# A change to a kernel

A Trainium2 kernel in Tile. Each change is traced through the code before it is run; then its result is given, and at the end why.

## The kernel

This version passes the check below. Parts that the changes do not touch are left out, as marked.

~~~python
from contextlib import ExitStack
from functools import partial
import concourse.bass as bass
import concourse.tile as tile
from concourse import mybir
from concourse.masks import make_identity
from concourse._compat import with_exitstack
F32 = mybir.dt.float32
AF = mybir.ActivationFunctionType
ALU = mybir.AluOpType
AX = mybir.AxisListType
PSUM = bass.MemoryType.PSUM
DRAM = bass.MemoryType.DRAM
P = 128
L = 512
NL = L // P
DM = 256
NM = DM // P
DI = 512
ND = DI // P
NS = 16
DTR = 16
XB, XC = 32, 64
XW = XC + NS
KW = 4
NE = 16
SL = 64
NSL = NE * SL
NSC = NSL // P
FF = 512
# ... lines 31 to 36 stand in the diff
    mv = pool.tile([P, k, 2], F32, tag=f"{tag}_mv", name=f"{tag}_mv")
    rs = pool.tile([P, k], F32, tag=f"{tag}_rs", name=f"{tag}_rs")
    for i in range(k):
        nc.vector.bn_stats(st[:, i, :], src[:, i, :])
        nc.vector.bn_aggr(mv[:, i, :], st[:, i, :])
    nc.gpsimd.tensor_scalar(rs, mv[:, :, 1], EPS, None, ALU.add)
    nc.gpsimd.tensor_tensor(rs, rs, neghalf[:, :k], ALU.pow)
    return mv, rs
def seq_layers(tc, ident, neghalf, a, out):
    nc = tc.nc
    nb = a["x"].shape[0]
    with ExitStack() as ctx:
        drams = ctx.enter_context(tc.tile_pool(name="drams", bufs=1, space=DRAM))
        x1_dram = drams.tile([nb, L, DM], F32, name="x1_dram")
        x2_dram = drams.tile([nb, NM, P, L], F32, name="x2_dram")
        s_dram = drams.tile([nb, NM, P, NSL], F32, name="s_dram")
        e_dram = drams.tile([NE, nb * SL, DM], F32, name="e_dram")
        const = ctx.enter_context(tc.tile_pool(name="m_const", bufs=1))
        p1 = ctx.enter_context(tc.tile_pool(name="m_p1", bufs=1))
        p2 = ctx.enter_context(tc.tile_pool(name="m_p2", bufs=2))
        p3 = ctx.enter_context(tc.tile_pool(name="m_p3", bufs=3))
        dram = ctx.enter_context(tc.tile_pool(name="m_dram", bufs=3, space=DRAM))
        ps = ctx.enter_context(tc.tile_pool(name="m_ps", bufs=3, space=PSUM))
# ... lines 60 to 65 stand in the diff
            count[0] += 1
            if tail and count[0] % 8 >= 3:
                return tail[0].tile([P, 512], F32, tag="tps", name=name)
            return ps.tile([P, 512], F32, tag="mps", name=name)
        def load_x(b):
            xt = p2.tile([P, NL, DM], F32, tag="x", name=f"x_{b}")
# ... lines 72 to 84 stand in the diff
            return t
        side = []
        for s, m in (("f", ""), ("b", "_b")):
            w = {}
            w["cw"] = const.tile([P, ND, KW], F32, name=f"cw_{s}")
            nc.sync.dma_start(w["cw"], a[f"conv{m}_w"].rearrange("(c p) o j -> p c (o j)", p=P))
            w["cb"] = channels(a[f"conv{m}_b"], f"cb_{s}")
            w["xT"] = const.tile([P, ND, XW], F32, name=f"xpT_{s}")
            src = a[f"x_proj{m}T"].rearrange("(c p) e -> p c e", p=P)
            nc.gpsimd.memset(w["xT"], 0.0)
# ... lines 95 to 100 stand in the diff
            w["A"] = const.tile([P, ND, NS], F32, name=f"A_{s}")
            nc.sync.dma_start(w["A"], a[f"A{m}_log"].rearrange("(c p) n -> p c n", p=P))
            nc.scalar.activation(w["A"], w["A"], AF.Exp)
            nc.vector.tensor_scalar(w["A"], w["A"], -1.0, None, ALU.mult)
            w["Ah"] = const.tile([P, ND, NS], F32, name=f"Ah_{s}")
            nc.vector.tensor_scalar(w["Ah"], w["A"], 0.5, None, ALU.mult)
            d = channels(a[f"D{m}"], f"D_{s}")
            w["diagD"] = const.tile([P, ND, P], F32, name=f"diagD_{s}")
            for c in range(ND):
# ... lines 110 to 192 stand in the diff
                pz = bank(f"pz_{q}")
                nc.tensor.matmul(
# ... lines 195 to 204 stand in the diff
                if r == 0:
                    edge, o, i = slice(L - 1, L), rr[:, 0 : L - 1][:, ::-1], slice(1, L)
                    ins = [t[:, i][:, ::-1] for t in (dt, pz)]
                else:
# ... lines 209 to 243 stand in the diff
                    dt, rr, du = v[c]
                    db = p3.tile([P, 2, L], F32, tag="db", name=f"db_{q}_{c}")
                    nc.gpsimd.tensor_tensor(db, du.unsqueeze(1).to_broadcast([P, 2, L]), bs, ALU.mult)
                    hg = p3.tile([P, 2, L], F32, tag="hg", name=f"hg_{q}_{c}", bufs=4)
                    for j in range(2):
                        s = slice(n + j, n + j + 1)
                        h = ps_h.tile([P, L], F32, tag="h", name=f"h_{q}_{c}_{j}")
                        nc.scalar.activation(h, dt, AF.Exp, scale=w["A"][:, c, s])
                        th = p3.tile([P, L], F32, tag="th", name=f"th_{q}_{c}_{j}")
                        nc.scalar.activation(th, rr, AF.Tanh, bias=LN_1E12 / 2, scale=w["Ah"][:, c, s])
                        if r == 0:
                            nc.vector.tensor_tensor_scan(h, h, db[:, j, :], 0.0, ALU.mult, ALU.add)
                        else:
                            nc.vector.tensor_tensor_scan(
                                h[:, ::-1], h[:, ::-1], db[:, j, ::-1], 0.0, ALU.mult, ALU.add
# ... lines 259 to 298 stand in the diff
        def moe_setup():
            sg, sb = channels(a["slot_g"], "slot_g"), channels(a["slot_b"], "slot_b")
            scale = const.tile([P, 1], F32, name="scale")
# ... lines 302 to 348 stand in the diff
                    for c in range(ND):
                        nc.tensor.matmul(
                            po[:, i * DM : (i + 1) * DM],
                            y[:, c, lc * P : (lc + 1) * P],
                            outT[:, c, :],
# ... lines 354 to 428 stand in the diff
            for ep in range(lo, hi):
                e0 = 2 * ep
                needs += [("Wg", e0), ("Wg", e0 + 1)]
                for e in (e0, e0 + 1):
                    needs += [("Wu", e), ("Wd", e)]
            got, used = {}, [0]
            def prefetch():
                while len(got) < min(used[0] + 3, len(needs)):
                    key, e = needs[len(got)]
                    t = p2.tile([P, 4 * DM], F32, tag="W", name=f"{key}_{g}_{e}", bufs=3)
                    src = a[key][e]
                    k = src.shape[0] // P
                    t = t.rearrange("p (k f) -> p k f", k=k)
                    nc.sync.dma_start(t, src.rearrange("(k p) f -> p k f", p=P))
                    got[key, e] = t
            def load_slots(ep):
                st = p1.tile([P, NM, 2, 2 * SL], F32, tag="st", name=f"st_{g}_{ep}")
                for k in range(NM):
                    nc.sync.dma_start(
                        st[:, k, :, :],
# ... lines 449 to 460 stand in the diff
                    for fc in range(NF):
                        for k in range(NM):
                            nc.tensor.matmul(
                                pg[:, fc * P : (fc + 1) * P],
                                got["Wg", e][:, k, fc * P : (fc + 1) * P],
                                st[:, k, :, j * SL : (j + 1) * SL],
# ... lines 467 to 524 stand in the diff
                nc.sync.dma_start(
# ... lines 526 to 634 stand in the diff
    const = ctx.enter_context(tc.tile_pool(name="const", bufs=1))
    ident = const.tile([P, P], F32, name="ident")
    make_identity(nc, ident)
    neghalf = const.tile([P, NSC], F32, name="neghalf")
    nc.gpsimd.memset(neghalf, -0.5)
    seq_layers(tc, ident, neghalf, a, out)
_ATTN = [
    "x", "conv_w", "conv_b", "dt_proj_b", "A_log", "D",
# ... lines 643 to 645 left out
_FFN = [
    "norm_g", "norm_b", "slot_g", "slot_b", "scale", "slot_embeds", "Wg", "bg", "Wu", "bu", "Wd", "bd",
]
def kernel(**inputs):
    import numpy as _np
    import concourse.bacc as _bacc
    from concourse.bass_utils import run_bass_kernel_spmd as _run
# ... lines 653 to 656 left out
    arrays, args = {}, {}
# ... lines 658 to 660 left out
        args[name] = nc.dram_tensor(
            f"in_{name}_dram", v.shape, mybir.dt.from_np(v.dtype), kind="ExternalInput"
        ).ap()
    shape = given["x"].shape
# ... lines 665 to 669 left out
~~~

## The check

Each version is built for the chip and then run in the instruction-level simulator with its race detector on. The run must end, and the outputs must be finite and agree with the reference within bounds. A version can fail by a data race, a semaphore race, a deadlock, NaN or inf, wrong values, a read of memory that it has not written, or a refusal by the build. The simulator fills memory that was never written with NaN and refuses most reads of bytes that still belong to an earlier tile. Tile gives a tile its slot at its first write; tiles of one tag take their slots in the order in which the code first writes them, while other ready work may be reordered; a deadlock over slots is found when the kernel is built. The race detector takes semaphore waits and drains, with what follows from them, as order. Queue order serves between TensorE's matmuls and transposes, except in the row-tile case below; on another engine it does not order a compute instruction's write after an earlier compute instruction's read, whatever the distance. It also counts as data races, when nothing orders them, two engines on one PSUM bank and 32-partition quadrant, reads included; two matmuls from different row tiles of one tiling mode into one bank and quadrant; and two Pool instructions in which different Q7 cores both read or both write the same 16 partitions, the cores being counted from each operand's start partition. A wait on an engine's compute instruction covers its earlier compute instructions. Most reads of SBUF or PSUM bytes last written under another tensor's name are refused, padding included.

## Change 1, to the kernel above

~~~diff
--- before.py
+++ after.py
@@ -31,6 +31,7 @@
 NF = FF // P
 EPS = 1e-5
 LN_1E12 = 27.631021115928547
+HOLD = -1
 def row_stats(nc, pool, src, neghalf, tag):
     k = src.shape[1]
     st = pool.tile([P, k, 6], F32, tag=f"{tag}_st", name=f"{tag}_st")
@@ -60,6 +61,7 @@
         scan_psum = ctx.enter_context(ExitStack())
         ps_acc = scan_psum.enter_context(tc.tile_pool(name="m_acc", bufs=2, space=PSUM))
         ps_h = scan_psum.enter_context(tc.tile_pool(name="m_h", bufs=3, space=PSUM))
+        BANKS = 3
         tail = []
         count = [0]
         def bank(name):
@@ -72,13 +74,9 @@
             nc.sync.dma_start(xt, a["x"][b].rearrange("(c p) d -> p c d", p=P))
             return xt
         xs = {0: load_x(0)}
-        inT = const.tile([P, NM, 2 * DI], F32, name="inT")
-        nc.sync.dma_start(inT, a["in_projT"].rearrange("(k p) e -> p k e", p=P))
         outT = const.tile([P, ND, DM], F32, name="outT")
         unit = const.tile([XW, 1], F32, name="unit")
         nc.vector.tensor_copy(unit, ident[:XW, DTR : DTR + 1])
-        halfI = const.tile([P, P], F32, name="halfI")
-        nc.vector.tensor_scalar(halfI, ident, 0.5, None, ALU.mult)
         def channels(src, name):
             t = const.tile([P, src.shape[0] // P], F32, name=name)
             nc.sync.dma_start(t, src.rearrange("(c p) -> p c", p=P))
@@ -95,6 +93,7 @@
             nc.sync.dma_start(w["xT"][:, :, :DTR], src[:, :, :DTR])
             nc.sync.dma_start(w["xT"][:, :, XB : XB + NS], src[:, :, DTR : DTR + NS])
             nc.sync.dma_start(w["xT"][:, :, XC:XW], src[:, :, DTR + NS :])
+            nc.vector.tensor_scalar(w["xT"][:, :, XC:XW], w["xT"][:, :, XC:XW], 0.5, None, ALU.mult)
             w["dtT"] = const.tile([DTR + 1, DI], F32, name=f"dtT_{s}")
             nc.sync.dma_start(w["dtT"][:DTR, :], a[f"dt_proj{m}T"])
             nc.sync.dma_start(w["dtT"][DTR : DTR + 1, :], a[f"dt_proj{m}_b"].unsqueeze(0))
@@ -110,83 +109,97 @@
                 nc.vector.tensor_scalar(w["diagD"][:, c, :], ident, d[:, c : c + 1], None, ALU.mult)
             side.append(w)
         nc.sync.dma_start(outT, a["out_projT"].rearrange("(c p) o -> p c o", p=P))
+        def late(ins):
+            return tc.keep_in_program_order(ins)
         def taps(dst, src, w, c, last):
-            nc.scalar.activation(dst, src, AF.Identity, scale=w["cw"][:, c, KW - 1 : KW])
+            late(
+                nc.scalar.activation(
+                    dst, src, AF.Identity, bias=w["cb"][:, c : c + 1], scale=w["cw"][:, c, KW - 1 : KW]
+                )
+            )
             for j in range(1, KW):
                 o = last if j == KW - 1 else dst
-                nc.vector.scalar_tensor_tensor(
+                ins = nc.vector.scalar_tensor_tensor(
                     o[:, j:], src[:, : L - j], w["cw"][:, c, KW - 1 - j : KW - j], dst[:, j:], ALU.mult, ALU.add
                 )
+                if j == 1:
+                    late(ins)
         def project(xT, e, name):
+            wt = p3.tile([P, NM, P], F32, tag="inw", name=f"w_{name}")
+            nc.sync.dma_start(wt, a["in_projT"].rearrange("(k p) e -> p k e", p=P)[:, :, e * P : (e + 1) * P])
             pp = bank(name)
             for k in range(NM):
-                nc.tensor.matmul(
-                    pp, inT[:, k, e * P : (e + 1) * P], xT[:, k, :], start=(k == 0), stop=(k == NM - 1)
-                )
+                nc.tensor.matmul(pp, wt[:, k, :], xT[:, k, :], start=(k == 0), stop=(k == NM - 1))
             return pp
-        def prep_forward(b, out):
+        def prep_forward(b, lo, hi, out):
             xt = xs[b]
-            xT = p1.tile([P, NM, L], F32, tag="xT", name=f"xT_{b}")
-            for k in range(NM):
-                pt = bank(f"ptx_{b}_{k}")
-                for lc in range(NL):
-                    nc.tensor.transpose(
-                        pt[:, lc * P : (lc + 1) * P], xt[:, lc, k * P : (k + 1) * P], ident
-                    )
-                nc.scalar.copy(xT[:, k, :], pt)
-                yield
-            xf = p1.tile([P, ND, L], F32, tag="xf", name=f"xf_{b}")
-            for c in range(ND):
+            if lo == 0:
+                out["xT"] = p1.tile([P, NM, L], F32, tag="xT", name=f"xT_{b}")
+                for k in range(NM):
+                    yield 1
+                    pt = bank(f"ptx_{b}_{k}")
+                    for lc in range(NL):
+                        nc.tensor.transpose(
+                            pt[:, lc * P : (lc + 1) * P], xt[:, lc, k * P : (k + 1) * P], ident
+                        )
+                    yield HOLD
+                    late(nc.scalar.copy(out["xT"][:, k, :], pt))
+                out["u"] = p1.tile([P, ND, L], F32, tag="xf", name=f"xf_{b}")
+            xT, xf = out["xT"], out["u"]
+            for c in range(lo, hi):
+                yield 1
                 pp = project(xT, c, f"pin_{b}_{c}")
+                yield HOLD
                 taps(xf[:, c, :], pp, side[0], c, xf[:, c, :])
-                yield
-            for c in range(ND):
-                nc.scalar.activation(xf[:, c, :], xf[:, c, :], AF.Silu, bias=side[0]["cb"][:, c : c + 1])
-            yield
-            out.update(xT=xT, u=xf)
-            yield from project_unit(b, 0, out)
+            if hi == ND:
+                yield 0
+                late(nc.scalar.activation(xf, xf, AF.Silu))
+                yield from project_unit(b, 0, out)
         def turn_back(b, fwd, out):
             xb = p1.tile([P, ND, L], F32, tag="xb", name=f"xb_{b}")
             for c in range(ND):
+                yield 1
                 pb = bank(f"pb_{b}_{c}")
                 taps(pb, fwd["u"][:, c, :], side[1], c, xb[:, c, :])
                 nc.scalar.copy(xb[:, c, 0 : KW - 1], pb[:, 0 : KW - 1])
-                yield
             out["u"] = xb
         def prep_backward(b, fwd, out):
             xb = out["u"]
             res = p1.tile([P, ND, L], F32, tag="res", name=f"res_{b}")
             for c in range(ND):
-                nc.scalar.activation(
-                    xb[:, c, :], xb[:, c, :], AF.Silu, bias=side[1]["cb"][:, c : c + 1]
-                )
-            for c in range(ND):
+                yield 1
                 pp = project(fwd["xT"], ND + c, f"pres_{b}_{c}")
-                nc.scalar.activation(res[:, c, :], pp, AF.Silu)
-            yield
+                yield HOLD
+                late(nc.scalar.copy(res[:, c, :], pp))
+            yield 0
+            late(nc.scalar.activation(xb, xb, AF.Silu))
+            with tc.high_priority():
+                nc.scalar.activation(res, res, AF.Silu)
             out["res"] = res
             yield from project_unit(b, 1, out)
         def project_unit(b, r, out):
             w = side[r]
             q = f"{b}_{r}"
+            yield 1
             px = bank(f"px_{q}")
             for c in range(ND):
                 nc.tensor.matmul(
                     px[:XW, :], w["xT"][:, c, :], out["u"][:, c, :], start=(c == 0), stop=(c == ND - 1)
                 )
-            xd = p1.tile([XW, L], F32, tag="xd", name=f"xd_{q}")
+            yield HOLD
+            xd = p1.tile([XW, L], F32, tag=f"xd_{r}", name=f"xd_{q}")
             bc = dram.tile([2, NS, L], F32, tag="bc", name=f"bc_{q}")
             if r == 0:
-                nc.scalar.activation(xd, px[:XW, :], AF.Identity, bias=unit)
+                late(nc.scalar.activation(xd, px[:XW, :], AF.Identity, bias=unit))
             else:
-                nc.scalar.activation(xd[: XB + NS, :], px[: XB + NS, :], AF.Identity, bias=unit[: XB + NS])
+                late(nc.scalar.activation(xd[: XB + NS, :], px[: XB + NS, :], AF.Identity, bias=unit[: XB + NS]))
                 nc.scalar.copy(xd[XC:XW, :], px[XC:XW, ::-1])
             nc.sync.dma_start(bc[0], xd[XB : XB + NS, :])
             nc.sync.dma_start(bc[1], xd[XC:XW, :])
             out.update(xd=xd, bc=bc)
-            yield
         def prep_pair(b, r, p, v):
             w = side[r]
+            yield 2
             pzs = []
             for c in (2 * p, 2 * p + 1):
                 q = f"{b}_{r}_{c}"
@@ -195,10 +208,17 @@
                     pz, w["dtT"][:, c * P : (c + 1) * P], v["xd"][: DTR + 1, :], start=True, stop=True
                 )
                 pzs.append((c, q, pz))
+            yield HOLD
             dts = {}
             for c, q, pz in pzs:
                 dts[c] = dt = p2.tile([P, L], F32, tag="dt", name=f"dt_{q}", bufs=4)
-                nc.scalar.activation(dt, pz, AF.Softplus)
+                if len(dts) == 1:
+                    act = nc.scalar.activation(dt, pz, AF.Softplus)
+                    late(act)
+                else:
+                    with tc.high_priority():
+                        nc.scalar.activation(dt, pz, AF.Softplus)
+            yield HOLD
             for c, q, pz in pzs:
                 dt = dts[c]
                 rr = p2.tile([P, L], F32, tag="rr", name=f"rr_{q}", bufs=4)
@@ -209,35 +229,38 @@
                     edge, o, i = slice(0, 1), rr[:, 1:L], slice(0, L - 1)
                     ins = [t[:, i] for t in (dt, pz)]
                 nc.gpsimd.memset(rr[:, edge], 0.0)
-                nc.vector.tensor_tensor_scan(o, ins[0], ins[1], 0.0, ALU.add, ALU.max)
+                late(nc.vector.tensor_tensor_scan(o, ins[0], ins[1], 0.0, ALU.add, ALU.max))
                 du = p2.tile([P, L], F32, tag="du", name=f"du_{q}", bufs=4)
                 nc.gpsimd.tensor_tensor(du, dt, v["u"][:, c, :], ALU.mult)
                 v[c] = (dt, rr, du)
-            yield
         pending = []
         evictions = []
         def add_up(depth):
             while len(pending) > depth:
-                first, last, c, hc, accs, w, u, extra, name = pending.pop(0)
+                first, unit, last, c, hc, accs, w, u, name, done = pending.pop(0)
                 if first:
                     accs[c] = ps_acc.tile([P, L], F32, tag="acc", name=name)
                 for j in range(2):
-                    nc.tensor.matmul(
-                        accs[c], halfI, hc[:, j, :], start=(first and j == 0), stop=(last and j == 1)
-                    )
-                if first:
+                    late(
+                        nc.tensor.matmul(
+                            accs[c], ident, hc[:, j, :], start=(first and j == 0), stop=(last and j == 1)
+                        )
+                    )
+                if unit:
                     nc.tensor.matmul(accs[c], w["diagD"][:, c, :], u[:, c, :], start=False, stop=False)
-                    if extra is not None:
-                        nc.tensor.matmul(accs[c], ident, extra[:, c, :], start=False, stop=False)
+                if last:
+                    evictions.append(partial(done, c))
         def evict():
             while evictions:
                 evictions.pop(0)()
-        def scan_pair(b, r, p, v, accs, extra, beside):
+        def scan_part(b, r, p, v, accs, done, then):
+            prep.drain()
+            prep.gens += [[1, g] for g in then]
             w = side[r]
             for n in range(0, NS, 2):
                 q = f"{b}_{r}_{p}_{n}"
                 bs = p3.tile([P, 2, L], F32, tag="bs", name=f"bs_{q}")
-                cs = p3.tile([P, 2, L], F32, tag="cs", name=f"cs_{q}")
+                cs = p3.tile([P, 2, L], F32, tag="cs", name=f"cs_{q}", bufs=2)
                 for t, rows in ((bs, v["bc"][0, n : n + 2, :]), (cs, v["bc"][1, n : n + 2, :])):
                     nc.sync.dma_start(t, rows.unsqueeze(0).to_broadcast([P, 2, L]))
                 for c in (2 * p, 2 * p + 1):
@@ -259,40 +282,62 @@
                             )
                         nc.vector.scalar_tensor_tensor(hg[:, j, :], th, 1.0, h, ALU.add, ALU.mult)
                     nc.gpsimd.tensor_tensor(hg, hg, cs, ALU.mult)
-                    pending.append((n == 0, n == NS - 2, c, hg, accs, w, v["u"], extra, f"acc_{q}_{c}"))
-                    add_up(1)
+                    pending.append(
+                        (r == n == 0, n == 0, r == 1 and n == NS - 2, c, hg, accs, w, v["u"], f"acc_{q}_{c}", done)
+                    )
                     evict()
-                    while beside:
-                        if next(beside[0], "end") != "end":
-                            break
-                        beside.pop(0)
-                    work.step()
-            for g in beside:
-                for _ in g:
-                    pass
-        class Work:
+                    beside_scan()
+                    add_up(2)
+        class Side:
             def __init__(self):
-                self.gens, self.left, self.credit = [], 0, 0.0
-            def add(self, steps, gen, first=False):
-                self.gens.insert(0 if first else len(self.gens), [steps, gen])
+                self.gens, self.hold, self.need, self.left, self.credit = [], None, 0, 0, 0.0
+            def add(self, steps, gen):
+                self.gens.append([steps, gen])
             def begin(self, scan_steps):
-                self.left = scan_steps
-            def step(self):
-                self.credit += sum(n for n, _ in self.gens) / max(self.left, 1)
+                self.left, self.credit = scan_steps, 0.0
+            def go(self):
+                at = count[0]
+                mark = next(self.gens[0][1], None)
+                if mark == HOLD:
+                    self.hold = at if self.hold is None else self.hold
+                    return
+                self.hold, self.need = None, mark or 0
+                if mark is None:
+                    self.gens.pop(0)
+            def take_up(self):
+                if self.hold is not None:
+                    self.go()
+            def piece(self):
+                while self.gens and self.hold is None:
+                    oldest = min([x.hold for x in sides if x.hold is not None], default=count[0])
+                    if count[0] - oldest + self.need > BANKS:
+                        return
+                    head = self.gens[0]
+                    head[0] = max(head[0] - 1, 1)
+                    fresh = len(head) == 2
+                    if fresh:
+                        head.append(True)
+                    self.go()
+                    if not fresh and (not self.gens or self.gens[0] is head):
+                        return
+            def paced_piece(self):
+                self.credit = min(self.credit + sum(x[0] for x in self.gens) / max(self.left, 1), 2.0)
                 self.left -= 1
-                while self.credit >= 1.0 and self.gens:
+                if self.credit >= 1.0 and self.gens and self.hold is None:
                     self.credit -= 1.0
-                    self.one()
-            def one(self):
-                head = self.gens[0]
-                if next(head[1], "end") == "end":
-                    self.gens.pop(0)
-                else:
-                    head[0] = max(head[0] - 1, 1)
+                    self.piece()
             def drain(self):
                 while self.gens:
-                    self.one()
-        work = Work()
+                    for x in sides:
+                        x.take_up()
+                    self.piece()
+        prep, front, back = sides = [Side(), Side(), Side()]
+        def beside_scan():
+            for x in sides:
+                x.take_up()
+            prep.piece()
+            back.paced_piece()
+            front.paced_piece()
         seT = const.tile([P, NM, NSL], F32, name="seT")
         gain, shift = channels(a["norm_g"], "norm_g"), channels(a["norm_b"], "norm_b")
         biases = {}
@@ -302,47 +347,51 @@
             nc.sync.dma_start(scale, a["scale"].unsqueeze(0).to_broadcast([P, 1]))
             for t in (sg, sb):
                 nc.vector.tensor_scalar(t, t, scale, None, ALU.mult)
-            se = p1.tile([P, NSC, DM], F32, tag="big", name="se")
+            se = p1.tile([P, NSC, DM], F32, tag="ceo", name="se")
             nc.sync.dma_start(se, a["slot_embeds"].rearrange("e (s) d -> (e s) d").rearrange("(c p) d -> p c d", p=P))
-            yield
+            yield 0
             mv, rs = row_stats(nc, p1, se, neghalf, "se")
-            yield
-            scaled(se, se, mv, rs, "se")
-            yield
+            sh = shifts(mv, rs, "se")
+            yield 0
+            scaled(se, se, sh, rs)
             for k in range(NM):
                 for h in range(NSC // 4):
+                    yield 1
                     pt = bank(f"pse_{k}_{h}")
                     for j in range(4):
                         nc.tensor.transpose(
                             pt[:, j * P : (j + 1) * P], se[:, h * 4 + j, k * P : (k + 1) * P], ident
                         )
+                    yield HOLD
                     nc.scalar.activation(
                         seT[:, k, h * 512 : (h + 1) * 512], pt, AF.Identity, bias=sb[:, k : k + 1], scale=sg[:, k : k + 1]
                     )
-                    yield
             for key in ("bg", "bu"):
                 rows = p1.tile([NE * NF, P], F32, tag="et", name=f"{key}_rows", bufs=2)
                 nc.sync.dma_start(rows, a[key].rearrange("e (c p) -> (e c) p", p=P))
+                yield 1
                 pt = bank(f"{key}_ps")
                 nc.tensor.transpose(pt[:, : NE * NF], rows, ident[: NE * NF, : NE * NF])
+                yield HOLD
                 t = const.tile([P, NE * NF], F32, name=f"{key}_cols")
                 nc.scalar.copy(t, pt[:, : NE * NF])
                 biases[key] = t
-                yield
-        def scaled(dst, src, mv, rs, tag):
-            k = src.shape[1]
-            sh = p2.tile([P, k], F32, tag=f"{tag}_sh", name=f"{tag}_sh")
+        def shifts(mv, rs, tag):
+            sh = p2.tile([P, mv.shape[1]], F32, tag=f"{tag}_sh", name=f"{tag}_sh")
             nc.gpsimd.tensor_tensor(sh, mv[:, :, 0], rs, ALU.mult)
             nc.gpsimd.tensor_scalar(sh, sh, -1.0, None, ALU.mult)
-            for i in range(k):
-                nc.scalar.activation(
+            return sh
+        def scaled(dst, src, sh, rs):
+            for i in range(src.shape[1]):
+                ins = nc.scalar.activation(
                     dst[:, i, :], src[:, i, :], AF.Identity, bias=sh[:, i : i + 1], scale=rs[:, i : i + 1]
                 )
+                if i == 0:
+                    late(ins)
         def finish(b, y):
-            yield
-            yield
             xt = xs.pop(b)
             for h in range(NL // 2):
+                yield 1
                 po = bank(f"po_{b}_{h}")
                 for i in range(2):
                     lc = 2 * h + i
@@ -354,75 +403,96 @@
                             start=(c == 0),
                             stop=(c == ND - 1),
                         )
+                yield HOLD
                 x2 = xt[:, 2 * h : 2 * h + 2, :].rearrange("p c d -> p (c d)")
-                nc.vector.tensor_tensor(x2, x2, po, ALU.add)
-                yield
+                late(nc.vector.tensor_tensor(x2, x2, po, ALU.add))
             mv, rs = row_stats(nc, p2, xt, neghalf, "m1")
-            yield
-            scaled(xt, xt, mv, rs, "m1")
-            nc.scalar.dma_start(x1_dram[b].rearrange("(c p) d -> p c d", p=P), xt)
+            sh = shifts(mv, rs, "m1")
             r2 = p2.tile([P, NL], F32, tag="m1_r2", name=f"m1_r2_{b}")
             nc.gpsimd.tensor_tensor(r2, mv[:, :, 1], rs, ALU.mult)
             nc.gpsimd.tensor_tensor(r2, r2, rs, ALU.mult)
             nc.gpsimd.tensor_scalar(r2, r2, EPS, None, ALU.add)
             nc.gpsimd.tensor_tensor(r2, r2, neghalf[:, :NL], ALU.pow)
-            yield
-            xn = p1.tile([P, NL, DM], F32, tag="tok", name=f"xn_{b}")
+            yield 0
+            scaled(xt, xt, sh, rs)
+            nc.scalar.dma_start(x1_dram[b].rearrange("(c p) d -> p c d", p=P), xt)
+            yield 0
+            xn = p1.tile([P, NL, DM], F32, tag="xn", name=f"xn_{b}")
             for i in range(NL):
-                nc.scalar.activation(xn[:, i, :], xt[:, i, :], AF.Identity, scale=r2[:, i : i + 1])
-            yield
+                ins = nc.scalar.activation(xn[:, i, :], xt[:, i, :], AF.Identity, scale=r2[:, i : i + 1])
+                if i == 0:
+                    late(ins)
             x2T = p1.tile([P, NM, L], F32, tag="x2T", name=f"x2T_{b}")
             for k in range(NM):
+                yield 1
                 pt = bank(f"px2_{b}_{k}")
                 for lc in range(NL):
                     nc.tensor.transpose(
                         pt[:, lc * P : (lc + 1) * P], xn[:, lc, k * P : (k + 1) * P], ident
                     )
-                nc.scalar.activation(
-                    x2T[:, k, :], pt, AF.Identity, bias=shift[:, k : k + 1], scale=gain[:, k : k + 1]
-                )
-                yield
+                yield HOLD
+                late(
+                    nc.scalar.activation(
+                        x2T[:, k, :], pt, AF.Identity, bias=shift[:, k : k + 1], scale=gain[:, k : k + 1]
+                    )
+                )
             nc.scalar.dma_start(x2_dram[b].rearrange("k p l -> p k l"), x2T)
             yield from dispatch(b, xn, x2T)
         def dispatch(b, xn, x2T):
             for sc in range(NSC):
                 i = f"{b}_{sc}"
+                yield 1
                 pl = bank(f"pl_{i}")
                 for k in range(NM):
                     nc.tensor.matmul(
                         pl, seT[:, k, sc * P : (sc + 1) * P], x2T[:, k, :], start=(k == 0), stop=(k == NM - 1)
                     )
+                yield HOLD
                 nm = p3.tile([P, 1], F32, tag="nm", name=f"nm_{i}")
-                nc.vector.reduce_max(nm, pl, AX.X, negate=True)
+                late(nc.vector.reduce_max(nm, pl, AX.X, negate=True))
                 et = p1.tile([P, L], F32, tag="et", name=f"et_{i}", bufs=2)
                 sm = p3.tile([P, 1], F32, tag="sm", name=f"sm_{i}")
                 nc.scalar.activation(et, pl, AF.Exp, bias=nm, accum_out=sm)
                 nc.vector.reciprocal(sm, sm)
                 nc.scalar.activation(et, et, AF.Identity, scale=sm)
-                yield
+                yield 1
                 pt = bank(f"pd_{i}")
                 for lc in range(NL):
                     nc.tensor.transpose(pt[:, lc * P : (lc + 1) * P], et[:, lc * P : (lc + 1) * P], ident)
-                if sc % 4 == 0:
-                    dis = p1.tile([P, NL, 512], F32, tag="big", name=f"dis_{i}")
-                nc.scalar.copy(
-                    dis[:, :, (sc % 4) * P : (sc % 4 + 1) * P], pt.rearrange("p (l s) -> p l s", s=P)
-                )
-                yield
-                if sc % 4 == 3:
-                    h = sc // 4
+                yield HOLD
+                if sc % 2 == 0:
+                    dis = p1.tile([P, NL, 256], F32, tag="dis", name=f"dis_{i}")
+                late(
+                    nc.scalar.copy(
+                        dis[:, :, (sc % 2) * P : (sc % 2 + 1) * P], pt.rearrange("p (l s) -> p l s", s=P)
+                    )
+                )
+                if sc % 2 == 1:
+                    yield 1
+                    h = sc // 2
+                    pq = bank(f"pq_{i}")
                     for k in range(NM):
-                        pq = bank(f"pq_{i}_{k}")
                         for lc in range(NL):
                             nc.tensor.matmul(
-                                pq, xn[:, lc, k * P : (k + 1) * P], dis[:, lc, :], start=(lc == 0), stop=(lc == NL - 1)
+                                pq[:, k * 256 : (k + 1) * 256],
+                                xn[:, lc, k * P : (k + 1) * P],
+                                dis[:, lc, :],
+                                start=(lc == 0),
+                                stop=(lc == NL - 1),
                             )
-                        sl = p1.tile([P, 512], F32, tag="sl", name=f"sl_{i}_{k}")
-                        nc.scalar.activation(
-                            sl, pq, AF.Identity, bias=shift[:, k : k + 1], scale=gain[:, k : k + 1]
+                    yield HOLD
+                    sl = p1.tile([P, NM, 256], F32, tag="sl", name=f"sl_{i}")
+                    for k in range(NM):
+                        ins = nc.scalar.activation(
+                            sl[:, k, :],
+                            pq[:, k * 256 : (k + 1) * 256],
+                            AF.Identity,
+                            bias=shift[:, k : k + 1],
+                            scale=gain[:, k : k + 1],
                         )
-                        nc.scalar.dma_start(s_dram[b, k, :, h * 512 : (h + 1) * 512], sl)
-                        yield
+                        if k == 0:
+                            late(ins)
+                    nc.scalar.dma_start(s_dram[b, :, :, h * 256 : (h + 1) * 256].rearrange("k p s -> p k s"), sl)
         def experts(g, lo, hi):
             b0, rows = 2 * g, 2 * SL
             needs = []
@@ -449,12 +519,54 @@
                         s_dram[b0 : b0 + 2, k, :, ep * 2 * SL : (ep + 1) * 2 * SL].rearrange("b p s -> p b s"),
                     )
                 return st
+            prefetch()
+            st = load_slots(lo)
+            yield 0
+            eos = []
+            def take_out():
+                e, po, bd = eos.pop(0)
+                eo = p2.tile([P, DM], F32, tag="eo", name=f"eo_{g}_{e}", bufs=1)
+                late(nc.vector.tensor_tensor(eo, po[:, :DM], bd, ALU.add))
+                nc.sync.dma_start(e_dram[e, b0 * SL : (b0 + 2) * SL, :], eo)
+            def up(e, j, st):
+                pu = bank(f"pu_{g}_{e}")
+                for fc in range(NF):
+                    for k in range(NM):
+                        nc.tensor.matmul(
+                            pu[:, fc * P : (fc + 1) * P],
+                            got["Wu", e][:, k, fc * P : (fc + 1) * P],
+                            st[:, k, :, j * SL : (j + 1) * SL],
+                            start=(k == 0),
+                            stop=(k == NM - 1),
+                        )
+                used[0] += 1
+                return pu
+            def times(e, ht, pu):
+                for fc in range(NF):
+                    ins = nc.vector.scalar_tensor_tensor(
+                        ht[:, fc, :],
+                        pu[:, fc * P : (fc + 1) * P],
+                        biases["bu"][:, e * NF + fc : e * NF + fc + 1],
+                        ht[:, fc, :],
+                        ALU.add,
+                        ALU.mult,
+                    )
+                    if fc == 0:
+                        late(ins)
+            def down(e, ht):
+                bd = p2.tile([P, DM], F32, tag="bd", name=f"bd_{g}_{e}", bufs=1)
+                nc.sync.dma_start(bd, a["bd"][e : e + 1, :].to_broadcast([P, DM]))
+                po = bank(f"peo_{g}_{e}")
+                for fc in range(NF):
+                    nc.tensor.matmul(
+                        po[:, :DM], ht[:, fc, :], got["Wd", e][:, fc, :], start=(fc == 0), stop=(fc == NF - 1)
+                    )
+                used[0] += 1
+                eos.append((e, po, bd))
             for ep in range(lo, hi):
                 e0 = 2 * ep
-                prefetch()
-                st = load_slots(ep)
-                yield
-                hts = []
+                yield 2
+                pgs = []
                 for j in range(2):
                     e = e0 + j
                     pg = bank(f"pg_{g}_{e}")
@@ -467,58 +579,38 @@
                                 start=(k == 0),
                                 stop=(k == NM - 1),
                             )
-                    hts.append((e, j, pg))
+                    pgs.append(pg)
                 used[0] += 2
-                for i, (e, j, pg) in enumerate(hts):
+                yield HOLD
+                prefetch()
+                hts = []
+                for j, pg in enumerate(pgs):
+                    e = e0 + j
                     ht = p2.tile([P, NF, rows], F32, tag="ht", name=f"ht_{g}_{e}")
                     for fc in range(NF):
-                        nc.scalar.activation(
-                            ht[:, fc, :],
-                            pg[:, fc * P : (fc + 1) * P],
-                            AF.Gelu,
-                            bias=biases["bg"][:, e * NF + fc : e * NF + fc + 1],
-                        )
-                    hts[i] = (e, j, ht)
-                prefetch()
-                yield
-                for e, j, ht in hts:
-                    bd = p2.tile([P, DM], F32, tag="bd", name=f"bd_{g}_{e}")
-                    nc.sync.dma_start(bd, a["bd"][e : e + 1, :].to_broadcast([P, DM]))
-                    pu = bank(f"pu_{g}_{e}")
-                    for fc in range(NF):
-                        for k in range(NM):
-                            nc.tensor.matmul(
-                                pu[:, fc * P : (fc + 1) * P],
-                                got["Wu", e][:, k, fc * P : (fc + 1) * P],
-                                st[:, k, :, j * SL : (j + 1) * SL],
-                                start=(k == 0),
-                                stop=(k == NM - 1),
-                            )
-                    for fc in range(NF):
-                        nc.vector.scalar_tensor_tensor(
-                            ht[:, fc, :],
-                            pu[:, fc * P : (fc + 1) * P],
-                            biases["bu"][:, e * NF + fc : e * NF + fc + 1],
-                            ht[:, fc, :],
-                            ALU.add,
-                            ALU.mult,
-                        )
-                    used[0] += 1
+                        args = (ht[:, fc, :], pg[:, fc * P : (fc + 1) * P], AF.Gelu)
+                        col = biases["bg"][:, e * NF + fc : e * NF + fc + 1]
+                        if j == fc == 0:
+                            late(nc.scalar.activation(*args, bias=col))
+                        else:
+                            with tc.high_priority():
+                                nc.scalar.activation(*args, bias=col)
+                    hts.append(ht)
+                for j in range(2):
+                    yield 1
+                    pu = up(e0 + j, j, st)
+                    if j == 1 and ep + 1 < hi:
+                        st = load_slots(ep + 1)
+                    yield HOLD
                     prefetch()
-                    yield
-                    po = bank(f"peo_{g}_{e}")
-                    for fc in range(NF):
-                        nc.tensor.matmul(
-                            po[:, :DM], ht[:, fc, :], got["Wd", e][:, fc, :], start=(fc == 0), stop=(fc == NF - 1)
-                        )
-                    eo = p2.tile([P, DM], F32, tag="eo", name=f"eo_{g}_{e}")
-                    nc.vector.tensor_tensor(eo, po[:, :DM], bd, ALU.add)
-                    nc.sync.dma_start(e_dram[e, b0 * SL : (b0 + 2) * SL, :], eo)
-                    used[0] += 1
+                    times(e0 + j, hts[j], pu)
+                    yield 1
+                    down(e0 + j, hts[j])
+                    yield HOLD
                     prefetch()
-                    yield
+                    take_out()
         def combine(b):
-            eo = p1.tile([P, NSC, DM + 1], F32, tag="big", name=f"ceo_{b}")
+            eo = p1.tile([P, NSC, DM + 1], F32, tag="ceo", name=f"ceo_{b}")
             nc.gpsimd.memset(eo[:, :, DM : DM + 1], 1.0)
             own = e_dram[:, b * SL : (b + 1) * SL, :]
             for j in range(2):
@@ -526,109 +618,122 @@
                     eo[j * SL : (j + 1) * SL, :, :DM],
                     own.rearrange("(c j) s o -> j s c o", j=2)[j],
                 )
-            x1 = p1.tile([P, NL, DM], F32, tag="tok", name=f"cx1_{b}")
+            x1 = p1.tile([P, NL, DM], F32, tag="cx1", name=f"cx1_{b}")
             nc.sync.dma_start(x1, x1_dram[b].rearrange("(c p) d -> p c d", p=P))
-            x2T = p1.tile([P, NM, L], F32, tag="x2T", name=f"cx2T_{b}")
-            nc.sync.dma_start(x2T, x2_dram[b].rearrange("k p l -> p k l"))
-            yield
-            yield
+            def load_x2(lc):
+                t = p2.tile([P, NM, P], F32, tag="cx2", name=f"cx2_{b}_{lc}")
+                nc.sync.dma_start(t, x2_dram[b, :, :, lc * P : (lc + 1) * P].rearrange("k p l -> p k l"))
+                return t
+            x2 = load_x2(0)
+            yield 0
+            prev = []
+            def take_in():
+                lc, po = prev.pop()
+                sm = p3.tile([P, 1], F32, tag="csm", name=f"csm_{b}_{lc}")
+                late(nc.vector.reciprocal(sm, po[:, DM : DM + 1]))
+                nc.vector.scalar_tensor_tensor(
+                    x1[:, lc, :], po[:, :DM], sm, x1[:, lc, :], ALU.mult, ALU.add
+                )
             for lc in range(NL):
                 i = f"{b}_{lc}"
+                yield 2
                 cls = []
-                nm = p3.tile([P, 3], F32, tag="cnm", name=f"cnm_{i}")
                 for h in range(2):
                     cl = bank(f"cl_{i}_{h}")
                     for k in range(NM):
                         nc.tensor.matmul(
                             cl,
-                            x2T[:, k, lc * P : (lc + 1) * P],
+                            x2[:, k, :],
                             seT[:, k, h * 512 : (h + 1) * 512],
                             start=(k == 0),
                             stop=(k == NM - 1),
                         )
-                    nc.vector.reduce_max(nm[:, h : h + 1], cl, AX.X)
                     cls.append(cl)
+                if lc + 1 < NL:
+                    x2 = load_x2(lc + 1)
+                yield HOLD
+                nm = p3.tile([P, 3], F32, tag="cnm", name=f"cnm_{i}")
+                late(nc.vector.reduce_max(nm[:, 0:1], cls[0], AX.X))
+                nc.vector.reduce_max(nm[:, 1:2], cls[1], AX.X)
                 nc.vector.reduce_max(nm[:, 2:3], nm[:, 0:2], AX.X, negate=True)
-                sm = p3.tile([P, 1], F32, tag="csm", name=f"csm_{i}")
                 cm = p1.tile([P, NSL], F32, tag="cm", name=f"cm_{i}")
                 for h in range(2):
                     nc.scalar.activation(cm[:, h * 512 : (h + 1) * 512], cls[h], AF.Exp, bias=nm[:, 2:3])
-                yield
-                ct = p1.tile([P, NSC, P], F32, tag="ct", name=f"ct_{i}")
+                yield 2
+                pts = []
                 for h in range(NSC // 4):
                     pt = bank(f"ctp_{i}_{h}")
                     for j in range(4):
                         sc = h * 4 + j
                         nc.tensor.transpose(pt[:, j * P : (j + 1) * P], cm[:, sc * P : (sc + 1) * P], ident)
-                    nc.scalar.copy(ct[:, 4 * h : 4 * h + 4, :], pt.rearrange("p (c n) -> p c n", n=P))
-                yield
+                    pts.append(pt)
+                yield HOLD
+                ct = p1.tile([P, NSC, P], F32, tag="ct", name=f"ct_{i}")
+                for h, pt in enumerate(pts):
+                    ins = nc.scalar.copy(ct[:, 4 * h : 4 * h + 4, :], pt.rearrange("p (c n) -> p c n", n=P))
+                    if h == 0:
+                        late(ins)
+                yield 1
                 po = bank(f"cpo_{i}")
                 for sc in range(NSC):
                     nc.tensor.matmul(
                         po[:, : DM + 1], ct[:, sc, :], eo[:, sc, :], start=(sc == 0), stop=(sc == NSC - 1)
                     )
-                nc.vector.reciprocal(sm, po[:, DM : DM + 1])
-                nc.vector.scalar_tensor_tensor(
-                    x1[:, lc, :], po[:, :DM], sm, x1[:, lc, :], ALU.mult, ALU.add
-                )
-                yield
+                prev.append((lc, po))
+                yield HOLD
+                take_in()
             mv, rs = row_stats(nc, p2, x1, neghalf, "c1")
-            yield
-            scaled(x1, x1, mv, rs, "c1")
+            sh = shifts(mv, rs, "c1")
+            yield 0
+            scaled(x1, x1, sh, rs)
             nc.scalar.dma_start(out[b].rearrange("(c p) d -> p c d", p=P), x1)
-            yield
-        def run(*gens):
-            for g in gens:
-                for _ in g:
-                    pass
-        FINISH, COMBINE, PAIR = 31, 16, 6
+        FINISH, COMBINE, PAIR = 26, 13, 5
         fwd = {}
-        run(prep_forward(0, fwd), prep_pair(0, 0, 0, fwd))
-        work.add(9, moe_setup())
+        for gen in (prep_forward(0, 0, ND, fwd), prep_pair(0, 0, 0, fwd)):
+            prep.add(1, gen)
+        prep.drain()
+        front.add(8, moe_setup())
         for b in range(nb):
             bwd, nxt, accs = {}, {}, {}
-            if b >= 2 and b % 2 == 0:
-                work.add(3 * PAIR, experts(b // 2 - 1, 0, 3))
-                if b >= 4:
-                    work.add(COMBINE, combine(b - 3))
-            if b >= 2 and b % 2 == 1:
-                work.add(5 * PAIR, experts(b // 2 - 1, 3, 8))
-                work.add(COMBINE, combine(b - 3))
-            work.begin(64)
-            yf = fwd["u"]
-            def keep(c, accs=accs, yf=yf):
-                nc.scalar.copy(yf[:, c, :], accs[c])
-            def gate(c, accs=accs, bwd=bwd):
+            if b >= 3 and b % 2 == 1:
+                g = (b - 3) // 2
+                back.add(8 * PAIR, experts(g, 0, 8))
+                back.add(COMBINE, combine(2 * g))
+                back.add(COMBINE, combine(2 * g + 1))
+            front.begin(64)
+            back.begin(128 if b % 2 == 1 and b + 1 < nb else 64)
+            def gate(c, b=b, accs=accs, bwd=bwd):
                 y = bwd["res"]
-                nc.vector.tensor_tensor(y[:, c, :], y[:, c, :], accs[c], ALU.mult)
-            def done(b=b, bwd=bwd):
-                work.add(FINISH, finish(b, bwd["res"]), first=True)
-            for p in range(2):
-                scan_pair(
-                    b, 0, p, fwd, accs, None,
-                    [turn_back(b, fwd, bwd), prep_pair(b, 0, 1, fwd)] if p == 0 else [prep_backward(b, fwd, bwd), prep_pair(b, 1, 0, bwd)],
-                )
-                evictions += [partial(keep, c) for c in (2 * p, 2 * p + 1)]
+                late(nc.vector.tensor_tensor(y[:, c, :], y[:, c, :], accs[c], ALU.mult))
+                if c == ND - 1:
+                    front.add(FINISH, finish(b, y))
+                    front.credit = 2.0
+            scan_part(
+                b, 0, 0, fwd, accs, None, [turn_back(b, fwd, bwd), prep_backward(b, fwd, bwd), prep_pair(b, 1, 0, bwd)]
+            )
+            scan_part(b, 1, 0, bwd, accs, gate, [prep_pair(b, 0, 1, fwd)])
+            then = [prep_pair(b, 1, 1, bwd)]
             if b + 1 < nb:
                 xs[b + 1] = load_x(b + 1)
-            for p in range(2):
-                beside = [prep_pair(b, 1, 1, bwd)]
-                if p == 1:
-                    beside = [prep_forward(b + 1, nxt), prep_pair(b + 1, 0, 0, nxt)] if b + 1 < nb else []
-                scan_pair(b, 1, p, bwd, accs, yf, beside)
-                evictions += [partial(gate, c) for c in (2 * p, 2 * p + 1)]
-            evictions.append(done)
+                then.append(prep_forward(b + 1, 0, 2, nxt))
+            scan_part(b, 0, 1, fwd, accs, None, then)
+            then = [prep_forward(b + 1, 2, ND, nxt), prep_pair(b + 1, 0, 0, nxt)] if b + 1 < nb else []
+            scan_part(b, 1, 1, bwd, accs, gate, then)
+            front.drain()
+            if b % 2 == 0:
+                back.drain()
             fwd = nxt
         add_up(0)
         evict()
         scan_psum.close()
         tail.append(ctx.enter_context(tc.tile_pool(name="t_ps", bufs=5, space=PSUM)))
-        if nb >= 4:
-            work.add(COMBINE, combine(nb - 3))
-        work.add(8 * PAIR, experts(nb // 2 - 1, 0, 8))
-        work.add(COMBINE, combine(nb - 2))
-        work.add(COMBINE, combine(nb - 1))
-        work.drain()
+        BANKS = 8
+        back.drain()
+        front.drain()
+        g = nb // 2 - 1
+        for gen in (experts(g, 0, 8), combine(2 * g), combine(2 * g + 1)):
+            back.add(1, gen)
+        back.drain()
 @with_exitstack
 def seq_postln_kernel(ctx: ExitStack, tc: tile.TileContext, a, out):
     nc = tc.nc
~~~

### Trace

1. Inventory, in order.
- `HOLD = -1`, `BANKS = 3`: constants for the new interleaver.
- `inT` and `halfI` go. `project` streams `wt` (tag `inw`, 3 slots). `xT[:, :, XC:XW]` is scaled by 0.5.
- `late` wraps `tc.keep_in_program_order`. `taps` takes the conv bias. `prep_forward` gets `lo, hi`. `turn_back` yields bank needs; `prep_backward`, `project_unit`, `prep_pair` yield bank needs and HOLD. Tags `xd_0`, `xd_1`.
- `add_up` keeps one PSUM accumulation over r = 0 and 1, depth 2. `scan_part` replaces `scan_pair`; `cs` has 2 slots.
- `Work` becomes three `Side` objects (prep, front, back) that share the `mps` banks.
- `moe_setup`, `finish`, `dispatch`, `experts`, `combine` get yields; tags `big` and `tok` are split into `ceo`, `dis`, `xn`, `cx1`, `cx2`; `bd` and `eo` get one slot.
- The driver loop runs (r,p) = (0,0),(1,0),(0,1),(1,1), with new pacing.

2. Does the factor one half survive? C rows come from `xT[:, :, XC:XW]`, now halved, and `add_up` uses `ident` in place of `halfI`. `hg` is (th+1)*h*cs, linear in C, so the product is the same. diagD was never halved. The scale follows the DMA into the same tile.

3. Bias: `bias=w["cb"]` enters once, in the first tap; each later tap adds `dst[:, j:]`. Backward columns 0 to 2 are copied from `pb`, which has it too. Silu without bias then agrees. ScalarE takes a per-partition scale and bias together.

4. Accumulation: `r == n == 0` is true only at r=0, n=0, so start is set once per c. r=1 adds to the same bank, diagD enters at each n=0, and stop comes at r=1, n=14. This equals the old forward sum plus backward. `m_acc` has 2 slots: accs[2] is first written at k=2 of scan (0,1). gate(0) is issued at k=1 and gate(1) at k=2, before that step's `add_up`. It closes.

5. Slot `xf` (p1, one slot): `prep_forward(b+1, 0, 2)` runs beside scan (0,1), where diagD still reads xf_b. Those reads come at k=2 (c=2) and k=3 (c=3). `prep_pair(b,1,1)` takes k=0 to k=2; the two xT transposes are issued at k=2 and k=3; the xf write cannot come before k=5. The last old read is traced first. xT_b has its last reader in `prep_backward(b)`, drained earlier.

6. Slot `res` (p1, one slot). `finish(b-1, y)` reads res_{b-1} in both `po` groups, and `prep_backward(b)` writes res_b. Is the second `po` group traced before the first copy to res_b? Take scan (0,0) of b without back work:
- k=0: pops c=2's last; turn_back uses bank 0.
- k=1: gate(2); pops c=3's last; bank 1.
- k=2: gate(3) adds `finish` and sets `front.credit = 2.0`; pb_2; front issues po h=0 and holds.
- k=3: front takes up and now needs 1. prep issues pb_3, turn_back ends, and the loop goes on into prep_backward: pres_0, HOLD at D, count D+1. front has credit 1.42; the test is 1+1 ≤ 3, so po h=1 is issued.
- k=4: `late(nc.scalar.copy(res[:, 0, :], pp))` is the first write of res_b. The order holds by one step.

7. Now b=3 with back work and nb=4: `back.begin(64)`, sum 66. k=0 credit 1.03: the piece reaches `yield 2`. k=1: two pg banks. k=2: taken up, then pu. k=3: taken up; prep holds at D; back's `down` takes one bank (D+2); front's test is 2+1=3, allowed. po h=1 precedes k=4. That case closes.

8. b=3 with nb > 4: `back.begin(128)`.
- k=0: 66/128 = 0.516.
- k=1: +66/127 = 1.035. The piece runs `yield 0`, then `yield 2`; credit 0.035, sum 64.
- k=2: +64/126 = 0.543, no piece.
- k=3: +64/125 = 1.055. prep has just issued pres_0 and holds at D. The test is `1 + 2 > 3`, false, so back issues pg for two experts; count D+3.
- Then front: `3 + 1 > 3` is true, so it returns with its credit spent (0.42). po h=1 is not traced.
- k=4: prep's take_up traces the copy into res_3, and then prep's piece issues pres_1 (D+3). Front credit is 0.85.
- k=5: another res_3 copy, pres_2 (D+4), then front at 1.28 traces po h=1 (D+5), reading res_2.

9. What follows from step 8? res_3 gets its slot only when res_2 is released, and that needs the po h=1 matmuls. Those need an `mps` slot. `ps` has 3, given in code order: pres_0, pres_1 and pres_2 come before po h=1. Each of the three is freed only by its copy into res_3, even if both pg banks are freed by their Gelus. So the copies wait for res_2, res_2 for po h=1, and po h=1 for a bank held by the copies. It is a cycle over slots. What `keep_in_program_order` does in detail is not printed, but the cycle does not need it.

10. Is nb > 4? The shape of x is not printed. The old code has a `b >= 4` branch and the new code a `128 if b % 2 == 1 and b + 1 < nb` branch. At nb=4 the first is dead, and the second acts only at b=1, where back has no work. Both point to more batches, without proof.

11. Remaining places. `W` prefetch: with used+3 and 3 slots, each refill follows the readers of the oldest tile. `st` is reloaded after `up` of j=1. x_{b+1} is loaded after 32 steps, when finish(b-1) is past its xt reads. s_dram for pair g is written by finishes drained before b=2g+3. `BANKS = 8` matches 3+5 banks in the tail. `dis[:, :, 0:256]` and the two pq halves fit one bank. No fault there.

12. Weighing: the numerics agree. The riskiest place is the `res` slot, guarded only by `front.credit = 2.0`. If the batch is over four, the bank budget defeats that guard at b=3, and the expected outcome is a slot deadlock found at the build. With nb=4 the order holds and a pass would be likely. The forecast is the deadlock.

Verdict before the run: it deadlocks (chance of passing: 36 in 100).

### Result

The version deadlocked.

~~~text
DeadlockException: Deadlock detected!
Tile bd_0_1_5751 (needed by I-5752, InstDMACopy from kernel.py::558) is waiting for a slot of tag 'bd' of pool 'm_p2' (bufs=1); all of that tag's slots are held by bd_0_0_5601.
Tile ceo_1_9152 (needed by I-9153, InstMemset from kernel.py::614) is waiting for a slot of tag 'ceo' of pool 'm_p1' (bufs=1); all of that tag's slots are held by ceo_0_8352.
Tile cx2_0_2_8573 (needed by I-8574, InstDMACopy from kernel.py::625) is waiting for a slot of tag 'cx2' of pool 'm_p2' (bufs=2); all of that tag's slots are held by cx2_0_0_8358, cx2_0_1_8416.
Tile cx1_1_9156 (needed by I-9157, InstDMACopy from kernel.py::622) is waiting for a slot of tag 'cx1' of pool 'm_p1' (bufs=1); all of that tag's slots are held by cx1_0_8356.
Tile x_4_6417 (needed by I-6418, InstDMACopy from kernel.py::74) is waiting for a slot of tag 'x' of pool 'm_p2' (bufs=2); all of that tag's slots are held by x_2_2675, x_3_4418.
Tile st_0_1_5682 (needed by I-5683, InstDMACopy from kernel.py::517) is waiting for a slot of tag 'st' of pool 'm_p1' (bufs=1); all of that tag's slots are held by st_0_0_5346.
Tile rr_3_0_2_5980 (needed by I-5981, InstMemset from kernel.py::231) is waiting for a slot of tag 'rr' of pool 'm_p2' (bufs=4); all of that tag's slots are held by rr_3_0_0_5052, rr_3_0_1_5057, rr_3_1_0_5741, rr_3_1_1_5746.
Tile res_3_5414 (needed by I-5462, InstTensorCopy from kernel.py::173) is waiting for a slot of tag 'res' of pool 'm_p1' (bufs=1); all of that tag's slots are held by res_2_3662.
Tile Wd_0_1_5569 (needed by I-5570, InstDMACopy from kernel.py::512) is waiting for a slot of tag 'W' of pool 'm_p2' (bufs=3); all of that tag's slots are held by Wd_0_0_5463, Wu_0_0_5344, Wu_0_1_5465.
Tile w_pin_4_0_6611 (needed by I-6612, InstDMACopy from kernel.py::129) is waiting for a slot of tag 'inw' of pool 'm_p3' (bufs=3); all of that tag's slots are held by w_pres_3_1_5477, w_pres_3_2_5501, w_pres_3_3_5575.
[cut]
~~~

## Trying a fix

Steps 8 and 9 found it: `res_3_5414` waits for `res_2_3662` at the copy in `prep_backward`. `x_4_6417` settles step 10: there are more than four batches. The second `po` group must be traced before that copy, so `front` has to claim its bank before `back`. The message is cut.

~~~diff
--- before.py
+++ after.py
@@ -337,6 +337,6 @@
                 x.take_up()
             prep.piece()
+            front.paced_piece()
             back.paced_piece()
-            front.paced_piece()
         seT = const.tile([P, NM, NSL], F32, name="seT")
         gain, shift = channels(a["norm_g"], "norm_g"), channels(a["norm_b"], "norm_b")
~~~

At k=3 all earlier holds are taken up, `prep` holds one bank, and `front` tests 1 + 1 against 3, so po h=1 precedes the first copy into `res_b` whatever `back` has queued. `back` may now be refused and lose credit, but its remainder is drained. No tile grows. The other waits in the message look like consequences, with releases traced first. The remaining risks are the cut lines, left-out code and a race that the deadlock hid. Chance of passing: 72 in 100.

The patched version passed the check.

The run confirms that putting `front` ahead of `back` removes the deadlock, though the patched version was not run on a chip. It cures the fault by the order of tracing alone. It gives up `back`'s first claim on the banks: at b=3, k=3 its test is 2 + 2 > 3, so its piece slips. `paced_piece` still spends credit before `piece` tests the budget, a place left to mend. The run does not test that loss alone.

## Why change 1 failed

Two rules decide the case: a tile of a one-slot tag is first written only after the old tile is released, and first writes within a tag follow code order. The message shows the first, and the check's text gives the second. Before the change no such guard was needed: `prep_backward` ran only beside the second scan of a batch, `done` put `finish` first in the one paced queue, `Work` tested no bank budget, and each piece took its bank and traced its copy together, with no `HOLD` between.

On a chip. The build stops while the instructions are being ordered, so no program exists and nothing reaches a chip.

The trace in hindsight. The forecast was right; step 8 decided it, and step 9 closed the cycle. Step 6, "front has credit 1.42": head is 24 after two decrements and left is 61, so 1.39. Step 8, "spent (0.42)", "0.85" and "1.28": 0.39, 0.79 and 1.20. Step 8, "traces po h=1 (D+5)": at k=5 back reaches 0.055 + 63/124 + 63/123, over 1, and issues `pu` at D+5 first, so `po` comes at D+6.

Step 11's "`dis[:, :, 0:256]` and the two pq halves fit one bank" holds for `pq` only: `dis` is an SBUF tile of pool `m_p1`, with NL x 256 fp32 per partition. Step 1 also counts `cx2` among the tiles split from `big` and `tok`: it replaces `cx2T`, whose tag was `x2T`. The trace named no second fault, and the patched version showed none.

To carry over. When interleaved generators share a bank budget and a single-slot tile passes from one to another, count credits and banks trip by trip, for every pacing value the loop sets, until the old tile's last read is shown to be traced before the new tile's first write, or to wait, by slot, data or order, neither for that write nor for work waiting on it. A credit boost is no guard if a budget test can refuse the piece.
